# A change to a kernel

A Trainium2 kernel in Tile for eight cores. Each change is traced through the code before it is run; then its result is given, and at the end why.

## The inputs

From the reference program:

~~~python
kernel_name = 'mk_xattn_ffn_d1_seqx_r4_b990bf'
~~~

The reference program's inputs, by name, type and shape, before any split over the cores:

~~~text
x: bfloat16 [4, 512, 512]
ctx_2048: bfloat16 [4, 1024, 512]
L0_xattn_Wq: bfloat16 [512, 512]
L0_xattn_Wg: bfloat16 [512, 512]
L0_xattn_bg: bfloat16 [512]
L0_xattn_Wkv: bfloat16 [1024, 512]
L0_xattn_Wo: bfloat16 [512, 512]
L0_ffn_Wr: bfloat16 [512, 8]
L0_ffn_We: bfloat16 [8, 512, 512]
L0_ffn_be: bfloat16 [8, 512]
~~~

## The kernel

This version passes the check below.

~~~python
from concourse import bass, mybir
BF = mybir.dt.bfloat16
F32 = mybir.dt.float32
AF = mybir.ActivationFunctionType
ALU = mybir.AluOpType
def input_shard_spec():
    return {
        "x": (("core_a", "core_b"), "hbm", None),
        "ctx_2048": (("core_a", "core_b"), "hbm", None),
    }
def kernel(tc, ins, outs):
    nc = tc.nc
    out = outs[0]
    x, ctx = ins["x"], ins["ctx_2048"]
    Wq, Wg, bg = ins["L0_xattn_Wq"], ins["L0_xattn_Wg"], ins["L0_xattn_bg"]
    Wkv, Wo = ins["L0_xattn_Wkv"], ins["L0_xattn_Wo"]
    Wr, We, be = ins["L0_ffn_Wr"], ins["L0_ffn_We"], ins["L0_ffn_be"]
    groups = [list(range(8))]
    pid = nc.vector.partition_id()
    with (
        tc.sbuf_pool(name="const", bufs=1) as cp,
        tc.sbuf_pool(name="work", bufs=2) as wp,
        tc.psum_pool(name="ps", bufs=4) as pp,
    ):
        ctx_sb = cp.tile([128, 4, 512], BF, name="ctx_sb")
        wkv_sb = cp.tile([128, 8, 512], BF, name="wkv_sb")
        x_sb = cp.tile([128, 2, 512], BF, name="x_sb")
        wq_sb = cp.tile([128, 4, 512], BF, name="wq_sb")
        wg_sb = cp.tile([128, 4, 512], BF, name="wg_sb")
        wo_sb = cp.tile([128, 4, 512], BF, name="wo_sb")
        we_sb = [cp.tile([128, 4, 512], BF, name=f"we_sb{e}") for e in range(8)]
        wr_sb = cp.tile([128, 4, 8], BF, name="wr_sb")
        be_sb = cp.tile([8, 512], BF, name="be_sb")
        bg4 = cp.tile([4, 128], BF, name="bg4")
        def rows(ap, n):
            return ap.rearrange("(j p) d -> p j d", p=128)
        ctx_r = ctx[0].rearrange("(j p) d -> p j d", p=128)
        wkv_r = Wkv.rearrange("(j p) d -> p j d", p=128)
        for j in range(4):
            nc.sync.dma_start(out=wkv_sb[:, j, :], in_=wkv_r[:, j, :])
            nc.scalar.dma_start(out=ctx_sb[:, j, :], in_=ctx_r[:, j, :])
        nc.sync.dma_start(out=wkv_sb[:, 4:6, :], in_=wkv_r[:, 4:6, :])
        nc.sync.dma_start(out=wkv_sb[:, 6:8, :], in_=wkv_r[:, 6:8, :])
        nc.sync.dma_start(out=x_sb[:], in_=x[0].rearrange("(j p) d -> p j d", p=128))
        nc.sync.dma_start(out=wq_sb[:], in_=rows(Wq, 4))
        nc.sync.dma_start(out=wg_sb[:], in_=rows(Wg, 4))
        nc.sync.dma_start(out=bg4[:], in_=bg.rearrange("(g p) -> g p", p=128))
        nc.sync.dma_start(out=wo_sb[:], in_=rows(Wo, 4))
        nc.sync.dma_start(out=wr_sb[:], in_=Wr.rearrange("(j p) e -> p j e", p=128))
        nc.sync.dma_start(out=be_sb[:], in_=be[:, :])
        for e in range(8):
            nc.sync.dma_start(out=we_sb[e][:], in_=We[e].rearrange("(j p) f -> p j f", p=128))
        ident = cp.tile([128, 128], BF, name="ident")
        ones = cp.tile([128, 128], BF, name="ones")
        mhalf = cp.tile([128, 2], F32, name="mhalf")
        nc.vector.memset(ones[:], 1.0)
        nc.vector.memset(mhalf[:], -0.5)
        nc.gpsimd.affine_select(
            out=ident[:], in_=ones[:], compare_op=ALU.is_equal, fill=0.0, base=0,
            pattern=[[-1, 128]], channel_multiplier=1,
        )
        def T(dst_list, name):
            pass
        ecount = [0]
        def evac(dst, src):
            if ecount[0] % 2 == 0:
                nc.vector.tensor_copy(out=dst, in_=src)
            else:
                nc.scalar.copy(out=dst, in_=src)
            ecount[0] += 1
        def transpose_w(w_nat, ot0, wT):
            for d2 in range(2):
                ps = pp.tile([128, 2, 512], BF, tag="tp", bufs=2, name="tp_ps")
                for dd in range(2):
                    dt = d2 * 2 + dd
                    for ot in range(4):
                        nc.tensor.transpose(
                            ps[:, dd, ot * 128 : ot * 128 + 128],
                            w_nat[:, ot0 + ot, dt * 128 : dt * 128 + 128],
                            ident[:],
                        )
                evac(wT[:, 2 * d2 : 2 * d2 + 2, :], ps[:])
        def transpose_rows(src, dst):
            ps = pp.tile([128, 4, 128], BF, tag="tp", bufs=2, name="tp_ps")
            for dt in range(4):
                nc.tensor.transpose(ps[:, dt, :], src[:, dt * 128 : dt * 128 + 128], ident[:])
            evac(dst, ps[:])
        wkT = cp.tile([128, 4, 512], BF, name="wkT")
        wvT = cp.tile([128, 4, 512], BF, name="wvT")
        ctxT = [cp.tile([128, 4, 128], BF, name=f"ctxT{s}") for s in range(4)]
        transpose_w(wkv_sb, 0, wkT)
        transpose_rows(ctx_sb[:, 0, :], ctxT[0][:])
        transpose_w(wkv_sb, 4, wvT)
        for s in range(1, 4):
            transpose_rows(ctx_sb[:, s, :], ctxT[s][:])
        kvps = [pp.tile([128, 2, 129], F32, tag=f"kv{i}", bufs=1, name=f"kvps{i}") for i in range(2)]
        for s in range(4):
            kp = pp.tile([128, 512], F32, tag="mm", name="kp")
            for dt in range(4):
                nc.tensor.matmul(kp[:], lhsT=ctxT[s][:, dt, :], rhs=wkT[:, dt, :], start=dt == 0, stop=dt == 3)
            ek = wp.tile([128, 512], BF, name="ek")
            nc.scalar.activation(ek[:], kp[:], AF.Exp)
            rk = wp.tile([128, 512], BF, name="rk")
            nc.vector.tensor_scalar(out=rk[:], in0=ek[:], scalar1=1.0, scalar2=None, op0=ALU.min)
            kf = wp.tile([128, 512], BF, name="kf")
            nc.vector.scalar_tensor_tensor(out=kf[:], in0=kp[:], scalar=0.0, in1=rk[:], op0=ALU.max, op1=ALU.add)
            vp = pp.tile([128, 4, 128], F32, tag="mm", name="vp")
            for dt in range(4):
                nc.tensor.matmul(vp[:], lhsT=ctxT[s][:, dt, :], rhs=wvT[:, dt, :], start=dt == 0, stop=dt == 3)
            va = wp.tile([128, 4, 129], BF, name="va")
            nc.scalar.copy(out=va[:, :, 0:128], in_=vp[:])
            nc.gpsimd.memset(va[:, :, 128:129], 1.0)
            for g in range(4):
                nc.tensor.matmul(
                    kvps[g // 2][:, g % 2, :], lhsT=kf[:, g * 128 : g * 128 + 128], rhs=va[:, g, :],
                    start=(s == 0 and g % 2 == 0), stop=(s == 3), skip_group_check=True,
                )
        kvc = cp.tile([128, 4, 33], BF, name="kvc")
        for i in range(2):
            for j in range(4):
                p = slice(32 * j, 32 * j + 32)
                eng = nc.vector.tensor_copy if j % 2 else nc.scalar.copy
                eng(out=kvc[p, 2 * i : 2 * i + 2, 0:32], in_=kvps[i][p, :, 32 * j : 32 * j + 32])
            nc.vector.tensor_copy(out=kvc[:, 2 * i : 2 * i + 2, 32:33], in_=kvps[i][:, :, 128:129])
        kva = cp.tile([128, 8, 132], BF, name="kva")
        with tc.collective(replica_groups=groups, shared_outs=[kva[:]], sems=1) as cc:
            (recv,) = cc.sems
            inc = cc.remote_dma_broadcast_einops(
                kva[:], kvc[:].rearrange("p g e -> p (g e)"), remote_sem=recv, repeat="R p f -> S p R f")
            cc.wait_inc(recv, inc, acquire=[kva[:]])
        def layernorm(src, dst, n):
            st = wp.tile([128, 6], F32, name="bn_st")
            nc.vector.bn_stats(out=st[:], in_=src)
            mv = wp.tile([128, 2], F32, name="bn_mv")
            nc.vector.bn_aggr(out=mv[:], in_=st[:])
            ve = wp.tile([128, 1], F32, name="bn_ve")
            nc.gpsimd.tensor_scalar_add(ve[:], mv[:, 1:2], 1e-5)
            rs = wp.tile([128, 1], F32, name="bn_rs")
            nc.gpsimd.tensor_tensor(out=rs[:], in0=ve[:], in1=mhalf[:, 0:1], op=ALU.pow)
            nc.vector.tensor_scalar(out=dst, in0=src, scalar1=mv[:, 0:1], scalar2=rs[:], op0=ALU.subtract, op1=ALU.mult)
        xnT = cp.tile([128, 4, 256], BF, name="xnT")
        for t in range(2):
            xn = wp.tile([128, 512], BF, name="xn")
            layernorm(x_sb[:, t, :], xn[:], t)
            transpose_rows(xn[:], xnT[:, :, t * 128 : t * 128 + 128])
        wqT = cp.tile([128, 4, 512], BF, name="wqT")
        wgT = cp.tile([128, 4, 512], BF, name="wgT")
        woT = cp.tile([128, 4, 512], BF, name="woT")
        transpose_w(wq_sb, 0, wqT)
        transpose_w(wg_sb, 0, wgT)
        bgT = cp.tile([128, 4], F32, name="bgT")
        bps = pp.tile([128, 4], BF, tag="tp", bufs=2, name="bps")
        nc.tensor.transpose(bps[:], bg4[:], ident[0:4, 0:4])
        nc.scalar.mul(bgT[:], bps[:], 0.5)
        qf = cp.tile([128, 4, 256], BF, name="qf")
        th = cp.tile([128, 4, 256], BF, name="th")
        for g2 in range(2):
            qp = pp.tile([128, 2, 256], F32, tag="mm", name="qp")
            for gg in range(2):
                g = g2 * 2 + gg
                for dt in range(4):
                    nc.tensor.matmul(qp[:, gg, :], lhsT=wqT[:, dt, g * 128 : g * 128 + 128], rhs=xnT[:, dt, :], start=dt == 0, stop=dt == 3)
            eq = wp.tile([128, 2, 256], BF, name="eq")
            nc.scalar.activation(eq[:], qp[:], AF.Exp)
            rq = wp.tile([128, 2, 256], BF, name="rq")
            nc.vector.tensor_scalar(out=rq[:], in0=eq[:], scalar1=1.0, scalar2=None, op0=ALU.min)
            nc.vector.scalar_tensor_tensor(out=qf[:, 2 * g2 : 2 * g2 + 2, :], in0=qp[:], scalar=0.0, in1=rq[:], op0=ALU.max, op1=ALU.add)
        for g2 in range(2):
            gp = pp.tile([128, 2, 256], F32, tag="mm", name="gp")
            for gg in range(2):
                g = g2 * 2 + gg
                for dt in range(4):
                    nc.tensor.matmul(gp[:, gg, :], lhsT=wgT[:, dt, g * 128 : g * 128 + 128], rhs=xnT[:, dt, :], start=dt == 0, stop=dt == 3)
                nc.scalar.activation(th[:, g, :], gp[:, gg, :], AF.Tanh, bias=bgT[:, g : g + 1], scale=0.5)
        transpose_w(wo_sb, 0, woT)
        bd = cp.tile([128, 4, 128], BF, name="bd")
        ksc = cp.tile([128, 64], BF, name="ksc")
        nc.gpsimd.memset(bd[:], 0.0)
        nc.gpsimd.memset(ksc[:], 0.0)
        kvs = cp.tile([128, 4, 33], BF, name="kvs")
        pair = (pid // 2) * 2
        nc.vector.tensor_tensor(
            out=kvs[:].rearrange("p g e -> p (g e)"), in0=kva[:, bass.ds(pair, 1), :].rearrange("p o f -> p (o f)"),
            in1=kva[:, bass.ds(pair + 1, 1), :].rearrange("p o f -> p (o f)"), op=ALU.add)
        for j in range(4):
            p = slice(32 * j, 32 * j + 32)
            nc.vector.tensor_copy(out=bd[p, :, 32 * j : 32 * j + 32], in_=kvs[p, :, 0:32])
            nc.vector.tensor_copy(
                out=ksc[p, j : j + 61 : 20], in_=kvs[p, :, 32:33].rearrange("p g o -> p (g o)"))
        dn = pp.tile([128, 2, 16], F32, tag="mm", name="dn")
        for t in range(2):
            for g in range(4):
                nc.tensor.matmul(dn[:, t, :], lhsT=qf[:, g, t * 128 : t * 128 + 128], rhs=ksc[:, g * 16 : g * 16 + 16], start=g == 0, stop=g == 3)
        de = wp.tile([128, 32], F32, name="de")
        nc.vector.tensor_scalar(out=de[:], in0=dn[:].rearrange("p t h -> p (t h)"), scalar1=1e-6, scalar2=2.0, op0=ALU.add, op1=ALU.mult)
        zr = wp.tile([128, 32], F32, name="zr")
        nc.vector.reciprocal(out=zr[:], in_=de[:])
        zx = wp.tile([128, 32, 32], BF, name="zx")
        nc.vector.tensor_copy(out=zx[:], in_=zr[:].unsqueeze(2).to_broadcast([128, 32, 32]))
        agT = cp.tile([128, 4, 256], BF, name="agT")
        for g2 in range(2):
            num = pp.tile([128, 2, 256], F32, tag="mm", name="num")
            zb = pp.tile([128, 2, 256], F32, tag="mm", name="zb")
            for gg in range(2):
                g = g2 * 2 + gg
                nc.tensor.matmul(num[:, gg, :], lhsT=bd[:, g, :], rhs=qf[:, g, :], start=True, stop=True)
            for gg in range(2):
                g = g2 * 2 + gg
                for t in range(2):
                    nc.tensor.matmul(zb[:, gg, t * 128 : t * 128 + 128], lhsT=zx[:, t * 16 + 4 * g : t * 16 + 4 * g + 4, :], rhs=ident[:], start=True, stop=True)
            tg = wp.tile([128, 2, 256], F32, name="tg")
            nc.vector.scalar_tensor_tensor(out=tg[:], in0=th[:, 2 * g2 : 2 * g2 + 2, :], scalar=1.0, in1=num[:], op0=ALU.add, op1=ALU.mult)
            nc.vector.tensor_tensor(out=agT[:, 2 * g2 : 2 * g2 + 2, :], in0=tg[:], in1=zb[:], op=ALU.mult)
        res = cp.tile([128, 2, 512], BF, name="res")
        for t in range(2):
            op = pp.tile([128, 512], F32, tag="mm", name="op")
            for g in range(4):
                nc.tensor.matmul(op[:], lhsT=agT[:, g, t * 128 : t * 128 + 128], rhs=woT[:, g, :], start=g == 0, stop=g == 3)
            x1 = wp.tile([128, 512], F32, name="x1")
            nc.vector.tensor_tensor(out=x1[:], in0=op[:], in1=x_sb[:, t, :], op=ALU.add)
            xn2 = wp.tile([128, 512], BF, name="xn2")
            layernorm(x1[:], xn2[:], t)
            x2T = wp.tile([128, 4, 128], BF, name="x2T")
            transpose_rows(xn2[:], x2T[:])
            lg = pp.tile([128, 8], F32, tag="mm", name="lg")
            for dt in range(4):
                nc.tensor.matmul(lg[:], lhsT=x2T[:, dt, :], rhs=wr_sb[:, dt, :], start=dt == 0, stop=dt == 3)
            m8 = wp.tile([128, 8], F32, name="m8")
            nc.vector.max(out=m8[:], in_=lg[:])
            nm = wp.tile([128, 1], F32, name="nm")
            nc.vector.tensor_scalar(out=nm[:], in0=m8[:, 0:1], scalar1=-1.0, scalar2=None, op0=ALU.mult)
            ex = wp.tile([128, 8], F32, name="ex")
            nc.scalar.activation(ex[:], lg[:], AF.Exp, bias=nm[:], scale=1.0)
            ge = wp.tile([128, 8], F32, name="ge")
            sm = wp.tile([128, 1], F32, name="sm")
            nc.vector.scalar_tensor_tensor(out=ge[:], in0=lg[:], scalar=m8[:, 1:2], in1=ex[:], op0=ALU.is_ge, op1=ALU.mult, accum_out=sm[:])
            rsm = wp.tile([128, 1], F32, name="rsm")
            nc.vector.reciprocal(out=rsm[:], in_=sm[:])
            gt = wp.tile([128, 8], F32, name="gt")
            nc.vector.tensor_scalar(out=gt[:], in0=ge[:], scalar1=rsm[:], scalar2=None, op0=ALU.mult)
            gb = wp.tile([128, 8], BF, name="gb")
            nc.vector.tensor_copy(out=gb[:], in_=gt[:])
            gtp = pp.tile([8, 128], BF, tag="tp", bufs=2, name="gtp")
            nc.tensor.transpose(gtp[:], gb[:], ident[:])
            gT = wp.tile([8, 128], BF, name="gT")
            nc.scalar.copy(out=gT[:], in_=gtp[:])
            bp = pp.tile([128, 512], F32, tag="mm", name="bp")
            nc.tensor.matmul(bp[:], lhsT=gT[:], rhs=be_sb[:], start=True, stop=True)
            acc = wp.tile([128, 512], F32, name="acc", bufs=3)
            nc.vector.tensor_tensor(out=acc[:], in0=bp[:], in1=x1[:], op=ALU.add)
            for e in range(8):
                ep = pp.tile([128, 512], F32, tag="mm", name="ep")
                for dt in range(4):
                    nc.tensor.matmul(ep[:], lhsT=x2T[:, dt, :], rhs=we_sb[e][:, dt, :], start=dt == 0, stop=dt == 3)
                dst = res[:, t, :] if e == 7 else None
                if e < 7:
                    nacc = wp.tile([128, 512], F32, name="acc", bufs=3)
                    dst = nacc[:]
                nc.vector.scalar_tensor_tensor(out=dst, in0=ep[:], scalar=gt[:, e : e + 1], in1=acc[:], op0=ALU.mult, op1=ALU.add)
                if e < 7:
                    acc = nacc
        allr = cp.tile([128, 8, 1024], BF, name="allr")
        with tc.collective(replica_groups=groups, shared_outs=[allr[:]], sems=1) as cc:
            (recv,) = cc.sems
            inc = cc.remote_dma_broadcast_einops(
                allr[:], res[:].rearrange("p t f -> p (t f)"), remote_sem=recv, repeat="R p f -> S p R f")
            cc.wait_inc(recv, inc, acquire=[allr[:]])
        o_r = out.rearrange("b (h t p) f -> p (b h) t f", h=2, t=2, p=128)
        for r in range(8):
            eng = nc.sync if r % 2 else nc.scalar
            eng.dma_start(out=o_r[:, r], in_=allr[:, r, :].rearrange("p (t f) -> p t f", t=2))
~~~

## The check

Each version is built for the chip and then run in the instruction-level simulator with its race detector on. The run must end, and the outputs must be finite and agree with the reference within bounds. A version can fail by a data race, a semaphore race, a deadlock, NaN or inf, wrong values, a read of memory that it has not written, or a refusal by the build. The simulator fills memory that was never written with NaN and refuses most reads of bytes that still belong to an earlier tile. Tile gives a tile its slot at its first write; tiles of one tag take their slots in the order in which the code first writes them, while other ready work may be reordered; a deadlock over slots is found when the kernel is built. The race detector takes semaphore waits and drains, with what follows from them, as order. Queue order serves between TensorE's matmuls and transposes, except in the row-tile case below; on another engine it does not order a compute instruction's write after an earlier compute instruction's read, whatever the distance. It also counts as data races, when nothing orders them, two engines on one PSUM bank and 32-partition quadrant, reads included; two matmuls from different row tiles of one tiling mode into one bank and quadrant; and two Pool instructions in which different Q7 cores both read or both write the same 16 partitions, the cores being counted from each operand's start partition. A wait on an engine's compute instruction covers its earlier compute instructions. Most reads of SBUF or PSUM bytes last written under another tensor's name are refused, padding included.

## Change 1, to the kernel above

~~~diff
--- before.py
+++ after.py
@@ -1,4 +1,9 @@
 from concourse import bass, mybir
+from concourse.libnrt import (
+    PhysicalAddress,
+    get_dma_mask_from_physical,
+    logical_to_physical_core_id,
+)
 BF = mybir.dt.bfloat16
 F32 = mybir.dt.float32
 AF = mybir.ActivationFunctionType
@@ -16,12 +21,16 @@
     Wkv, Wo = ins["L0_xattn_Wkv"], ins["L0_xattn_Wo"]
     Wr, We, be = ins["L0_ffn_Wr"], ins["L0_ffn_We"], ins["L0_ffn_be"]
     groups = [list(range(8))]
-    pid = nc.vector.partition_id()
+    pid = nc.partition_id()
     with (
         tc.sbuf_pool(name="const", bufs=1) as cp,
         tc.sbuf_pool(name="work", bufs=2) as wp,
         tc.psum_pool(name="ps", bufs=4) as pp,
     ):
+        def mm_tile(shape, name):
+            return pp.tile(shape, F32, tag="mm", bufs=4, name=name)
+        def tp_tile(shape, name, dt=BF):
+            return pp.tile(shape, dt, tag="tp", bufs=2, name=name)
         ctx_sb = cp.tile([128, 4, 512], BF, name="ctx_sb")
         wkv_sb = cp.tile([128, 8, 512], BF, name="wkv_sb")
         x_sb = cp.tile([128, 2, 512], BF, name="x_sb")
@@ -32,95 +41,112 @@
         wr_sb = cp.tile([128, 4, 8], BF, name="wr_sb")
         be_sb = cp.tile([8, 512], BF, name="be_sb")
         bg4 = cp.tile([4, 128], BF, name="bg4")
-        def rows(ap, n):
+        def rows(ap):
             return ap.rearrange("(j p) d -> p j d", p=128)
-        ctx_r = ctx[0].rearrange("(j p) d -> p j d", p=128)
-        wkv_r = Wkv.rearrange("(j p) d -> p j d", p=128)
-        for j in range(4):
-            nc.sync.dma_start(out=wkv_sb[:, j, :], in_=wkv_r[:, j, :])
-            nc.scalar.dma_start(out=ctx_sb[:, j, :], in_=ctx_r[:, j, :])
-        nc.sync.dma_start(out=wkv_sb[:, 4:6, :], in_=wkv_r[:, 4:6, :])
-        nc.sync.dma_start(out=wkv_sb[:, 6:8, :], in_=wkv_r[:, 6:8, :])
-        nc.sync.dma_start(out=x_sb[:], in_=x[0].rearrange("(j p) d -> p j d", p=128))
-        nc.sync.dma_start(out=wq_sb[:], in_=rows(Wq, 4))
-        nc.sync.dma_start(out=wg_sb[:], in_=rows(Wg, 4))
-        nc.sync.dma_start(out=bg4[:], in_=bg.rearrange("(g p) -> g p", p=128))
-        nc.sync.dma_start(out=wo_sb[:], in_=rows(Wo, 4))
-        nc.sync.dma_start(out=wr_sb[:], in_=Wr.rearrange("(j p) e -> p j e", p=128))
-        nc.sync.dma_start(out=be_sb[:], in_=be[:, :])
-        for e in range(8):
-            nc.sync.dma_start(out=we_sb[e][:], in_=We[e].rearrange("(j p) f -> p j f", p=128))
+        ctx_r, wkv_r = rows(ctx[0]), rows(Wkv)
+        with tc.high_priority():
+            nc.sync.dma_start(out=wkv_sb[:, 0:2, :], in_=wkv_r[:, 0:2, :])
+            nc.scalar.dma_start(out=ctx_sb[:, 0, :], in_=ctx_r[:, 0, :])
+            nc.sync.dma_start(out=wkv_sb[:, 2:4, :], in_=wkv_r[:, 2:4, :])
+            nc.scalar.dma_start(out=ctx_sb[:, 1, :], in_=ctx_r[:, 1, :])
+            nc.sync.dma_start(out=wkv_sb[:, 4:6, :], in_=wkv_r[:, 4:6, :])
+            nc.sync.dma_start(out=wkv_sb[:, 6:8, :], in_=wkv_r[:, 6:8, :])
+            nc.sync.dma_start(out=ctx_sb[:, 2:4, :], in_=ctx_r[:, 2:4, :])
+            nc.sync.dma_start(out=x_sb[:], in_=rows(x[0]))
+            nc.sync.dma_start(out=wq_sb[:], in_=rows(Wq))
+            nc.sync.dma_start(out=wg_sb[:], in_=rows(Wg))
+            nc.sync.dma_start(out=bg4[:], in_=bg.rearrange("(g p) -> g p", p=128))
+            nc.sync.dma_start(out=wo_sb[:], in_=rows(Wo))
+            nc.sync.dma_start(out=wr_sb[:], in_=rows(Wr))
+            nc.sync.dma_start(out=be_sb[:], in_=be[:, :])
+            for e in range(8):
+                nc.sync.dma_start(out=we_sb[e][:], in_=rows(We[e]))
         ident = cp.tile([128, 128], BF, name="ident")
         ones = cp.tile([128, 128], BF, name="ones")
-        mhalf = cp.tile([128, 2], F32, name="mhalf")
+        mhalf = cp.tile([128, 1], F32, name="mhalf")
         nc.vector.memset(ones[:], 1.0)
         nc.vector.memset(mhalf[:], -0.5)
         nc.gpsimd.affine_select(
             out=ident[:], in_=ones[:], compare_op=ALU.is_equal, fill=0.0, base=0,
             pattern=[[-1, 128]], channel_multiplier=1,
         )
-        def T(dst_list, name):
-            pass
-        ecount = [0]
-        def evac(dst, src):
-            if ecount[0] % 2 == 0:
+        bd = cp.tile([128, 4, 128], BF, name="bd")
+        ksc = cp.tile([128, 64], BF, name="ksc")
+        nc.vector.memset(bd[:], 0.0)
+        nc.vector.memset(ksc[:], 0.0)
+        va = [cp.tile([128, 4, 129], BF, name=f"va{s}") for s in range(4)]
+        for s in range(4):
+            nc.gpsimd.memset(va[s][:, :, 128:129], 1.0)
+        def evac(eng, dst, src):
+            if eng == "v":
                 nc.vector.tensor_copy(out=dst, in_=src)
             else:
                 nc.scalar.copy(out=dst, in_=src)
-            ecount[0] += 1
-        def transpose_w(w_nat, ot0, wT):
+        def transpose_w(w_nat, ot0, wT, engs):
             for d2 in range(2):
-                ps = pp.tile([128, 2, 512], BF, tag="tp", bufs=2, name="tp_ps")
-                for dd in range(2):
-                    dt = d2 * 2 + dd
-                    for ot in range(4):
+                ps = tp_tile([128, 2, 512], "tp_ps")
+                for ot in range(4):
+                    for dd in range(2):
+                        dt = d2 * 2 + dd
                         nc.tensor.transpose(
                             ps[:, dd, ot * 128 : ot * 128 + 128],
                             w_nat[:, ot0 + ot, dt * 128 : dt * 128 + 128],
                             ident[:],
                         )
-                evac(wT[:, 2 * d2 : 2 * d2 + 2, :], ps[:])
-        def transpose_rows(src, dst):
-            ps = pp.tile([128, 4, 128], BF, tag="tp", bufs=2, name="tp_ps")
+                evac(engs[d2], wT[:, 2 * d2 : 2 * d2 + 2, :], ps[:])
+        def transpose_rows(src, dst, eng):
+            ps = tp_tile([128, 4, 128], "tp_ps")
             for dt in range(4):
                 nc.tensor.transpose(ps[:, dt, :], src[:, dt * 128 : dt * 128 + 128], ident[:])
-            evac(dst, ps[:])
+            evac(eng, dst, ps[:])
         wkT = cp.tile([128, 4, 512], BF, name="wkT")
         wvT = cp.tile([128, 4, 512], BF, name="wvT")
         ctxT = [cp.tile([128, 4, 128], BF, name=f"ctxT{s}") for s in range(4)]
-        transpose_w(wkv_sb, 0, wkT)
-        transpose_rows(ctx_sb[:, 0, :], ctxT[0][:])
-        transpose_w(wkv_sb, 4, wvT)
-        for s in range(1, 4):
-            transpose_rows(ctx_sb[:, s, :], ctxT[s][:])
-        kvps = [pp.tile([128, 2, 129], F32, tag=f"kv{i}", bufs=1, name=f"kvps{i}") for i in range(2)]
-        for s in range(4):
-            kp = pp.tile([128, 512], F32, tag="mm", name="kp")
+        kvps = [pp.tile([128, 2, 129], F32, tag="kvo", bufs=2, name=f"kvps{i}") for i in range(2)]
+        def k_tile(s):
+            kp = mm_tile([128, 512], "kp")
             for dt in range(4):
                 nc.tensor.matmul(kp[:], lhsT=ctxT[s][:, dt, :], rhs=wkT[:, dt, :], start=dt == 0, stop=dt == 3)
             ek = wp.tile([128, 512], BF, name="ek")
             nc.scalar.activation(ek[:], kp[:], AF.Exp)
             rk = wp.tile([128, 512], BF, name="rk")
             nc.vector.tensor_scalar(out=rk[:], in0=ek[:], scalar1=1.0, scalar2=None, op0=ALU.min)
-            kf = wp.tile([128, 512], BF, name="kf")
+            kf = wp.tile([128, 512], BF, name="kf", bufs=4)
             nc.vector.scalar_tensor_tensor(out=kf[:], in0=kp[:], scalar=0.0, in1=rk[:], op0=ALU.max, op1=ALU.add)
-            vp = pp.tile([128, 4, 128], F32, tag="mm", name="vp")
+            return kf
+        def v_tile(s):
+            vp = mm_tile([128, 4, 128], "vp")
             for dt in range(4):
                 nc.tensor.matmul(vp[:], lhsT=ctxT[s][:, dt, :], rhs=wvT[:, dt, :], start=dt == 0, stop=dt == 3)
-            va = wp.tile([128, 4, 129], BF, name="va")
-            nc.scalar.copy(out=va[:, :, 0:128], in_=vp[:])
-            nc.gpsimd.memset(va[:, :, 128:129], 1.0)
+            nc.scalar.copy(out=va[s][:, :, 0:128], in_=vp[:])
+        def kv_acc(s, kf):
             for g in range(4):
                 nc.tensor.matmul(
-                    kvps[g // 2][:, g % 2, :], lhsT=kf[:, g * 128 : g * 128 + 128], rhs=va[:, g, :],
+                    kvps[g // 2][:, g % 2, :], lhsT=kf[:, g * 128 : g * 128 + 128], rhs=va[s][:, g, :],
                     start=(s == 0 and g % 2 == 0), stop=(s == 3), skip_group_check=True,
                 )
+        transpose_w(wkv_sb, 0, wkT, "va")
+        transpose_rows(ctx_sb[:, 0, :], ctxT[0][:], "v")
+        transpose_rows(ctx_sb[:, 1, :], ctxT[1][:], "a")
+        kfs = [k_tile(0), k_tile(1)]
+        transpose_w(wkv_sb, 4, wvT, "va")
+        transpose_rows(ctx_sb[:, 2, :], ctxT[2][:], "v")
+        transpose_rows(ctx_sb[:, 3, :], ctxT[3][:], "v")
+        v_tile(0)
+        v_tile(1)
+        kfs.append(k_tile(2))
+        kv_acc(0, kfs[0])
+        v_tile(2)
+        kv_acc(1, kfs[1])
+        kfs.append(k_tile(3))
+        v_tile(3)
+        kv_acc(2, kfs[2])
+        kv_acc(3, kfs[3])
         kvc = cp.tile([128, 4, 33], BF, name="kvc")
         for i in range(2):
             for j in range(4):
                 p = slice(32 * j, 32 * j + 32)
-                eng = nc.vector.tensor_copy if j % 2 else nc.scalar.copy
-                eng(out=kvc[p, 2 * i : 2 * i + 2, 0:32], in_=kvps[i][p, :, 32 * j : 32 * j + 32])
+                nc.vector.tensor_copy(out=kvc[p, 2 * i : 2 * i + 2, 0:32], in_=kvps[i][p, :, 32 * j : 32 * j + 32])
             nc.vector.tensor_copy(out=kvc[:, 2 * i : 2 * i + 2, 32:33], in_=kvps[i][:, :, 128:129])
         kva = cp.tile([128, 8, 132], BF, name="kva")
         with tc.collective(replica_groups=groups, shared_outs=[kva[:]], sems=1) as cc:
@@ -128,34 +154,37 @@
             inc = cc.remote_dma_broadcast_einops(
                 kva[:], kvc[:].rearrange("p g e -> p (g e)"), remote_sem=recv, repeat="R p f -> S p R f")
             cc.wait_inc(recv, inc, acquire=[kva[:]])
-        def layernorm(src, dst, n):
+        def stats(src):
             st = wp.tile([128, 6], F32, name="bn_st")
             nc.vector.bn_stats(out=st[:], in_=src)
             mv = wp.tile([128, 2], F32, name="bn_mv")
             nc.vector.bn_aggr(out=mv[:], in_=st[:])
+            return mv
+        def rstd(mv):
             ve = wp.tile([128, 1], F32, name="bn_ve")
             nc.gpsimd.tensor_scalar_add(ve[:], mv[:, 1:2], 1e-5)
             rs = wp.tile([128, 1], F32, name="bn_rs")
-            nc.gpsimd.tensor_tensor(out=rs[:], in0=ve[:], in1=mhalf[:, 0:1], op=ALU.pow)
-            nc.vector.tensor_scalar(out=dst, in0=src, scalar1=mv[:, 0:1], scalar2=rs[:], op0=ALU.subtract, op1=ALU.mult)
+            nc.gpsimd.tensor_tensor(out=rs[:], in0=ve[:], in1=mhalf[:], op=ALU.pow)
+            return rs
         xnT = cp.tile([128, 4, 256], BF, name="xnT")
         for t in range(2):
             xn = wp.tile([128, 512], BF, name="xn")
-            layernorm(x_sb[:, t, :], xn[:], t)
-            transpose_rows(xn[:], xnT[:, :, t * 128 : t * 128 + 128])
+            mv = stats(x_sb[:, t, :])
+            rs = rstd(mv)
+            nc.vector.tensor_scalar(out=xn[:], in0=x_sb[:, t, :], scalar1=mv[:, 0:1], scalar2=rs[:], op0=ALU.subtract, op1=ALU.mult)
+            transpose_rows(xn[:], xnT[:, :, t * 128 : t * 128 + 128], "a")
         wqT = cp.tile([128, 4, 512], BF, name="wqT")
         wgT = cp.tile([128, 4, 512], BF, name="wgT")
         woT = cp.tile([128, 4, 512], BF, name="woT")
-        transpose_w(wq_sb, 0, wqT)
-        transpose_w(wg_sb, 0, wgT)
+        transpose_w(wq_sb, 0, wqT, "va")
         bgT = cp.tile([128, 4], F32, name="bgT")
-        bps = pp.tile([128, 4], BF, tag="tp", bufs=2, name="bps")
+        bps = tp_tile([128, 4], "bps")
         nc.tensor.transpose(bps[:], bg4[:], ident[0:4, 0:4])
         nc.scalar.mul(bgT[:], bps[:], 0.5)
         qf = cp.tile([128, 4, 256], BF, name="qf")
         th = cp.tile([128, 4, 256], BF, name="th")
         for g2 in range(2):
-            qp = pp.tile([128, 2, 256], F32, tag="mm", name="qp")
+            qp = mm_tile([128, 2, 256], "qp")
             for gg in range(2):
                 g = g2 * 2 + gg
                 for dt in range(4):
@@ -165,18 +194,14 @@
             rq = wp.tile([128, 2, 256], BF, name="rq")
             nc.vector.tensor_scalar(out=rq[:], in0=eq[:], scalar1=1.0, scalar2=None, op0=ALU.min)
             nc.vector.scalar_tensor_tensor(out=qf[:, 2 * g2 : 2 * g2 + 2, :], in0=qp[:], scalar=0.0, in1=rq[:], op0=ALU.max, op1=ALU.add)
+        transpose_w(wg_sb, 0, wgT, "va")
         for g2 in range(2):
-            gp = pp.tile([128, 2, 256], F32, tag="mm", name="gp")
+            gp = mm_tile([128, 2, 256], "gp")
             for gg in range(2):
                 g = g2 * 2 + gg
                 for dt in range(4):
                     nc.tensor.matmul(gp[:, gg, :], lhsT=wgT[:, dt, g * 128 : g * 128 + 128], rhs=xnT[:, dt, :], start=dt == 0, stop=dt == 3)
                 nc.scalar.activation(th[:, g, :], gp[:, gg, :], AF.Tanh, bias=bgT[:, g : g + 1], scale=0.5)
-        transpose_w(wo_sb, 0, woT)
-        bd = cp.tile([128, 4, 128], BF, name="bd")
-        ksc = cp.tile([128, 64], BF, name="ksc")
-        nc.gpsimd.memset(bd[:], 0.0)
-        nc.gpsimd.memset(ksc[:], 0.0)
         kvs = cp.tile([128, 4, 33], BF, name="kvs")
         pair = (pid // 2) * 2
         nc.vector.tensor_tensor(
@@ -184,88 +209,120 @@
             in1=kva[:, bass.ds(pair + 1, 1), :].rearrange("p o f -> p (o f)"), op=ALU.add)
         for j in range(4):
             p = slice(32 * j, 32 * j + 32)
-            nc.vector.tensor_copy(out=bd[p, :, 32 * j : 32 * j + 32], in_=kvs[p, :, 0:32])
             nc.vector.tensor_copy(
                 out=ksc[p, j : j + 61 : 20], in_=kvs[p, :, 32:33].rearrange("p g o -> p (g o)"))
-        dn = pp.tile([128, 2, 16], F32, tag="mm", name="dn")
+        for j in range(4):
+            p = slice(32 * j, 32 * j + 32)
+            nc.vector.tensor_copy(out=bd[p, :, 32 * j : 32 * j + 32], in_=kvs[p, :, 0:32])
+        agT = [cp.tile([128, 4, 128], BF, name=f"agT{t}") for t in range(2)]
+        dn = mm_tile([128, 2, 16], "dn")
         for t in range(2):
             for g in range(4):
                 nc.tensor.matmul(dn[:, t, :], lhsT=qf[:, g, t * 128 : t * 128 + 128], rhs=ksc[:, g * 16 : g * 16 + 16], start=g == 0, stop=g == 3)
         de = wp.tile([128, 32], F32, name="de")
         nc.vector.tensor_scalar(out=de[:], in0=dn[:].rearrange("p t h -> p (t h)"), scalar1=1e-6, scalar2=2.0, op0=ALU.add, op1=ALU.mult)
-        zr = wp.tile([128, 32], F32, name="zr")
-        nc.vector.reciprocal(out=zr[:], in_=de[:])
-        zx = wp.tile([128, 32, 32], BF, name="zx")
-        nc.vector.tensor_copy(out=zx[:], in_=zr[:].unsqueeze(2).to_broadcast([128, 32, 32]))
-        agT = cp.tile([128, 4, 256], BF, name="agT")
-        for g2 in range(2):
-            num = pp.tile([128, 2, 256], F32, tag="mm", name="num")
-            zb = pp.tile([128, 2, 256], F32, tag="mm", name="zb")
-            for gg in range(2):
-                g = g2 * 2 + gg
-                nc.tensor.matmul(num[:, gg, :], lhsT=bd[:, g, :], rhs=qf[:, g, :], start=True, stop=True)
-            for gg in range(2):
-                g = g2 * 2 + gg
-                for t in range(2):
-                    nc.tensor.matmul(zb[:, gg, t * 128 : t * 128 + 128], lhsT=zx[:, t * 16 + 4 * g : t * 16 + 4 * g + 4, :], rhs=ident[:], start=True, stop=True)
-            tg = wp.tile([128, 2, 256], F32, name="tg")
-            nc.vector.scalar_tensor_tensor(out=tg[:], in0=th[:, 2 * g2 : 2 * g2 + 2, :], scalar=1.0, in1=num[:], op0=ALU.add, op1=ALU.mult)
-            nc.vector.tensor_tensor(out=agT[:, 2 * g2 : 2 * g2 + 2, :], in0=tg[:], in1=zb[:], op=ALU.mult)
-        res = cp.tile([128, 2, 512], BF, name="res")
+        zr = wp.tile([128, 32], BF, name="zr")
+        with nc.allow_low_precision("z is a matmul operand"):
+            nc.vector.reciprocal(out=zr[:], in_=de[:])
         for t in range(2):
-            op = pp.tile([128, 512], F32, tag="mm", name="op")
-            for g in range(4):
-                nc.tensor.matmul(op[:], lhsT=agT[:, g, t * 128 : t * 128 + 128], rhs=woT[:, g, :], start=g == 0, stop=g == 3)
-            x1 = wp.tile([128, 512], F32, name="x1")
-            nc.vector.tensor_tensor(out=x1[:], in0=op[:], in1=x_sb[:, t, :], op=ALU.add)
-            xn2 = wp.tile([128, 512], BF, name="xn2")
-            layernorm(x1[:], xn2[:], t)
+            ts = slice(t * 128, t * 128 + 128)
+            num = mm_tile([128, 4, 128], "num")
+            zb = mm_tile([128, 4, 128], "zb")
+            for g in range(4):
+                nc.tensor.matmul(num[:, g, :], lhsT=bd[:, g, :], rhs=qf[:, g, ts], start=True, stop=True)
+            for g in range(4):
+                zl = zr[:, t * 16 + 4 * g : t * 16 + 4 * g + 4].unsqueeze(2).to_broadcast([128, 4, 32])
+                nc.tensor.matmul(zb[:, g, :], lhsT=zl, rhs=ident[:], start=True, stop=True)
+            tg = wp.tile([128, 4, 128], F32, name="tg")
+            nc.vector.scalar_tensor_tensor(out=tg[:], in0=th[:, :, ts], scalar=1.0, in1=num[:], op0=ALU.add, op1=ALU.mult)
+            nc.vector.tensor_tensor(out=agT[t][:], in0=tg[:], in1=zb[:], op=ALU.mult)
+        transpose_w(wo_sb, 0, woT, "aa")
+        ops, x2Ts, gts, accs = [], [], [], []
+        for t in range(2):
+            op = pp.tile([128, 512], F32, tag="kvo", bufs=2, name="op")
+            nc.tensor.matmul(op[:], lhsT=ident[:], rhs=x_sb[:, t, :], start=True, stop=False, skip_group_check=True)
+            for g in range(4):
+                nc.tensor.matmul(op[:], lhsT=agT[t][:, g, :], rhs=woT[:, g, :], start=False, stop=g == 3, skip_group_check=True)
+            mv = stats(op[:])
+            hi = wp.tile([128, 512], BF, name="hi")
+            nc.vector.tensor_scalar(out=hi[:], in0=op[:], scalar1=mv[:, 0:1], scalar2=None, op0=ALU.subtract)
+            rs = rstd(mv)
             x2T = wp.tile([128, 4, 128], BF, name="x2T")
-            transpose_rows(xn2[:], x2T[:])
-            lg = pp.tile([128, 8], F32, tag="mm", name="lg")
-            for dt in range(4):
-                nc.tensor.matmul(lg[:], lhsT=x2T[:, dt, :], rhs=wr_sb[:, dt, :], start=dt == 0, stop=dt == 3)
+            transpose_rows(hi[:], x2T[:], "a")
+            lo = wp.tile([128, 512], BF, name="lo")
+            nc.vector.scalar_tensor_tensor(out=lo[:], in0=op[:], scalar=mv[:, 0:1], in1=hi[:], op0=ALU.subtract, op1=ALU.subtract)
+            loT = wp.tile([128, 4, 128], BF, name="loT")
+            transpose_rows(lo[:], loT[:], "a")
+            lg = tp_tile([128, 8], "lg", F32)
+            for dt in range(4):
+                nc.tensor.matmul(lg[:], lhsT=x2T[:, dt, :], rhs=wr_sb[:, dt, :], start=dt == 0, stop=False)
+            for dt in range(4):
+                nc.tensor.matmul(lg[:], lhsT=loT[:, dt, :], rhs=wr_sb[:, dt, :], start=False, stop=dt == 3)
+            ls = wp.tile([128, 8], F32, name="ls")
+            nc.vector.tensor_scalar(out=ls[:], in0=lg[:], scalar1=rs[:], scalar2=None, op0=ALU.mult)
             m8 = wp.tile([128, 8], F32, name="m8")
-            nc.vector.max(out=m8[:], in_=lg[:])
+            nc.vector.max(out=m8[:], in_=ls[:])
             nm = wp.tile([128, 1], F32, name="nm")
-            nc.vector.tensor_scalar(out=nm[:], in0=m8[:, 0:1], scalar1=-1.0, scalar2=None, op0=ALU.mult)
+            nc.gpsimd.tensor_scalar(out=nm[:], in0=m8[:, 0:1], scalar1=-1.0, scalar2=0.0, op0=ALU.mult, op1=ALU.add)
             ex = wp.tile([128, 8], F32, name="ex")
-            nc.scalar.activation(ex[:], lg[:], AF.Exp, bias=nm[:], scale=1.0)
+            nc.scalar.activation(ex[:], ls[:], AF.Exp, bias=nm[:], scale=1.0)
             ge = wp.tile([128, 8], F32, name="ge")
             sm = wp.tile([128, 1], F32, name="sm")
-            nc.vector.scalar_tensor_tensor(out=ge[:], in0=lg[:], scalar=m8[:, 1:2], in1=ex[:], op0=ALU.is_ge, op1=ALU.mult, accum_out=sm[:])
+            nc.vector.scalar_tensor_tensor(out=ge[:], in0=ls[:], scalar=m8[:, 1:2], in1=ex[:], op0=ALU.is_ge, op1=ALU.mult, accum_out=sm[:])
             rsm = wp.tile([128, 1], F32, name="rsm")
             nc.vector.reciprocal(out=rsm[:], in_=sm[:])
             gt = wp.tile([128, 8], F32, name="gt")
-            nc.vector.tensor_scalar(out=gt[:], in0=ge[:], scalar1=rsm[:], scalar2=None, op0=ALU.mult)
+            nc.vector.tensor_scalar(out=gt[:], in0=ge[:], scalar1=rsm[:], scalar2=rs[:], op0=ALU.mult, op1=ALU.mult)
             gb = wp.tile([128, 8], BF, name="gb")
-            nc.vector.tensor_copy(out=gb[:], in_=gt[:])
-            gtp = pp.tile([8, 128], BF, tag="tp", bufs=2, name="gtp")
+            nc.vector.tensor_scalar(out=gb[:], in0=ge[:], scalar1=rsm[:], scalar2=None, op0=ALU.mult)
+            gtp = tp_tile([8, 128], "gtp")
             nc.tensor.transpose(gtp[:], gb[:], ident[:])
             gT = wp.tile([8, 128], BF, name="gT")
             nc.scalar.copy(out=gT[:], in_=gtp[:])
-            bp = pp.tile([128, 512], F32, tag="mm", name="bp")
-            nc.tensor.matmul(bp[:], lhsT=gT[:], rhs=be_sb[:], start=True, stop=True)
-            acc = wp.tile([128, 512], F32, name="acc", bufs=3)
-            nc.vector.tensor_tensor(out=acc[:], in0=bp[:], in1=x1[:], op=ALU.add)
+            nc.tensor.matmul(op[:], lhsT=gT[:], rhs=be_sb[:], start=False, stop=True, skip_group_check=True)
+            acc = wp.tile([128, 512], F32, name="acc0")
+            nc.scalar.copy(out=acc[:], in_=op[:])
+            x2Ts.append(x2T)
+            gts.append(gt)
+            accs.append(acc)
+        res = [cp.tile([128, 512], BF, name="res0"), cp.tile([128, 256], BF, name="res1"), cp.tile([128, 256], BF, name="res2")]
+        chunks = [(0, 0, 512), (1, 0, 256), (1, 256, 256)]
+        for c, (t, f0, n) in enumerate(chunks):
+            acc = accs[t][:, f0 : f0 + n]
             for e in range(8):
-                ep = pp.tile([128, 512], F32, tag="mm", name="ep")
+                ep = mm_tile([128, n], "ep")
                 for dt in range(4):
-                    nc.tensor.matmul(ep[:], lhsT=x2T[:, dt, :], rhs=we_sb[e][:, dt, :], start=dt == 0, stop=dt == 3)
-                dst = res[:, t, :] if e == 7 else None
+                    nc.tensor.matmul(ep[:], lhsT=x2Ts[t][:, dt, :], rhs=we_sb[e][:, dt, f0 : f0 + n], start=dt == 0, stop=dt == 3)
                 if e < 7:
-                    nacc = wp.tile([128, 512], F32, name="acc", bufs=3)
+                    nacc = wp.tile([128, n], F32, name=f"acc{n}", bufs=3)
                     dst = nacc[:]
-                nc.vector.scalar_tensor_tensor(out=dst, in0=ep[:], scalar=gt[:, e : e + 1], in1=acc[:], op0=ALU.mult, op1=ALU.add)
-                if e < 7:
-                    acc = nacc
-        allr = cp.tile([128, 8, 1024], BF, name="allr")
-        with tc.collective(replica_groups=groups, shared_outs=[allr[:]], sems=1) as cc:
-            (recv,) = cc.sems
-            inc = cc.remote_dma_broadcast_einops(
-                allr[:], res[:].rearrange("p t f -> p (t f)"), remote_sem=recv, repeat="R p f -> S p R f")
-            cc.wait_inc(recv, inc, acquire=[allr[:]])
+                else:
+                    dst = res[c][:]
+                nc.vector.scalar_tensor_tensor(out=dst, in0=ep[:], scalar=gts[t][:, e : e + 1], in1=acc, op0=ALU.mult, op1=ALU.add)
+                acc = dst
+        allr = [cp.tile([128, 7, n], BF, name=f"allr{c}") for c, (t, f0, n) in enumerate(chunks)]
+        with tc.collective(replica_groups=groups, shared_outs=[a[:] for a in allr], sems=3) as cc:
+            for arm in tc.SwitchCoreId([mybir.EngineType.Pool], n=512):
+                rank = arm.logical % 8
+                root = logical_to_physical_core_id(arm.logical - rank, arm.node_id_4, trn_type="TRN2")
+                pa = PhysicalAddress.from_phys(root, node_id=arm.node_id_4)
+                if rank:
+                    mask = get_dma_mask_from_physical(arm.pa.phys, root)
+                    for c in range(3):
+                        cc.remote_dma(allr[c][:, rank - 1, :], res[c][:], remote_sem=cc.sems[c],
+                                      pid=pa.pnc, routing_id=pa.rid, dma_engine_mask=mask)
+                else:
+                    cc.wait_entry_barrier(synchronizes=[a[:] for a in allr])
+                    masks = [
+                        get_dma_mask_from_physical(
+                            logical_to_physical_core_id(arm.logical + r, arm.node_id_4, trn_type="TRN2"), root)
+                        for r in range(1, 8)
+                    ]
+                    tot = sum(bin(m).count("1") for m in masks)
+                    for c in range(3):
+                        cc.wait_inc(cc.sems[c], tot, acquire=[allr[c][:]])
         o_r = out.rearrange("b (h t p) f -> p (b h) t f", h=2, t=2, p=128)
-        for r in range(8):
-            eng = nc.sync if r % 2 else nc.scalar
-            eng.dma_start(out=o_r[:, r], in_=allr[:, r, :].rearrange("p (t f) -> p t f", t=2))
+        with tc.If(pid == 0):
+            for c, (t, f0, n) in enumerate(chunks):
+                nc.sync.dma_start(out=o_r[:, 0, t, f0 : f0 + n], in_=res[c][:])
+                nc.sync.dma_start(out=o_r[:, 1:8, t, f0 : f0 + n], in_=allr[c][:])
~~~

### Trace

1. Hunks in order.
- Imports: three `libnrt` helpers.
- `pid` now comes from `nc.partition_id()`; `mm_tile` (4 slots) and `tp_tile` (2 slots) are added.
- Loads: merged slices under `tc.high_priority()`.
- Constants: `bd`, `ksc` and the ones column of four `va` tiles move to the start. `evac` names its engine.
- K/V: `kvps` uses tag `kvo` with bufs=2; the loop becomes `k_tile`, `v_tile`, `kv_acc`; `kf` gets 4 slots.
- Layernorm splits into `stats` and `rstd`.
- Attention: `zr` is BF and is broadcast as `lhsT`; `num` and `zb` are per token tile; `agT` becomes two tiles.
- FFN: `op` (tag `kvo`) accumulates x, attention and expert bias; hi/lo split; `rs` is folded into the gates.
- Experts: three chunks, accumulators `acc512` and `acc256`.
- End: a gather to rank 0 through `SwitchCoreId`, with stores under `tc.If(pid == 0)`.

2. Loads. Is every slice of `wkv_sb` and `ctx_sb` still written? wkv: 0:2, 2:4, 4:6, 6:8. ctx: 0, 1, 2:4. All eight and all four rows are covered. `rows(Wr)` and `rows(We[e])` use the same split into `p j d`. Closed.

3. PSUM space. mm 4 + tp 2 + kvo 2 = 8 banks. The largest tp tile is [128, 2, 512] BF, 2048 bytes; the largest mm tile is 512 F32, 2048 bytes; `op` is 2048 bytes. It fits exactly.

4. K/V order. Slots of mm: kp0, kp1, vp0, vp1, kp2, vp2, kp3, vp3. kp2 takes kp0's slot, which is free once kf0 has been computed. kf0 to kf3 have four slots. `ek` and `rk` are consumed within each `k_tile`. Nothing waits on a later tile. `kv_acc(0)` has start on g=0 and g=2, the first matmul in each bank. The g=1 matmul has no start, finds its bits clear and overwrites, one of the two idioms that the Trainium skill's PSUM page gives for groups sharing a bank. For s=1..3 the bits are set and it adds. `va[s]` has column 128 from Pool and 0:128 from ScalarE, so all 129 columns are written before the read.

5. Transpose slots. Order: wk (2), ctx0, ctx1, wv (2), ctx2, ctx3, xn (2), wq (2), bps, wg (2), wo (2), then per t: hi, lo, lg, gtp. Each is evacuated by one instruction needing no later tp tile. For lg, dependencies are x2T and loT, both evacuated earlier; its slot returns when `ls` is written, and gtp depends on `ls`, not the reverse. No cycle. The bf16 transposes have even unit-step runs (128 or 4), so pairs land aligned.

6. Does the zeroing of `bd` and `ksc` still precede the copies? VectorE memsets and copies touch the same tiles, so Tile tracks the write after write. `ksc[p, j : j + 61 : 20]` gives columns j, 20+j, 40+j, 60+j, i.e. 16g + 4g + j: head 4g+j in group g. This matches `ksc[:, g * 16 : g * 16 + 16]`.

7. `zl` takes 4 columns of `zr` and repeats each 32 times: 128 stationary columns, BF, with a step of 0 in a free dim. Is that legal? The partition dim still steps one row; later dims are element steps, and bf16 matches `ident`. For t=1, g=3, columns are 28..31 of 32, in range. Result: zb[m, n] = z of head m//32 for token n, the same as the former `zx` copy. `zr` is rounded to BF where `zx` was, so the precision matches. The reciprocal's BF output sits under `allow_low_precision`.

8. `num` for t: lhsT `bd[:, g, :]`, rhs `qf[:, g, ts]`, 128 columns, each start=True on its own columns. A later start clears bits, not data, and nothing accumulates later, so g=0 stays intact. `tg` has one PSUM input (`num`) and the product has one (`zb`). num0, zb0, num1, zb1 fill four mm slots; earlier qp, gp and dn are released by their readers.

9. `op`: matmul of `ident` with `x_sb[:, t, :]`, start=True, gives x exactly; four `woT` matmuls add. VectorE reads follow, then the bias matmul with start=False. Are the bits still set? Only TensorE changes them, and the only start in that bank is the first matmul, as the tile owns the bank. So the bias adds onto x1. VectorE and ScalarE reads leave bits alone. The reads `stats`, `hi`, `lo` precede it through lo → loT → lg → ls → gb → gT. The bias matmul has K=8 against K=128 before it; the same gT chain puts completed work between them, so row tiles cannot overlap. op0 and op1 take the two kvo slots after both kvps have been copied to kvc, which needs nothing of op.

10. FFN values. hi = bf16(x1 - mean), lo = (x1 - mean) - hi; logits = rs·(hi+lo)·Wr, which equals the normalized logits to about bf16 weight precision, better than before. Expert sum uses hi only with gate `ge·rsm·rs`; the bias uses `ge·rsm` without rs. Both correct. `rsm` and `rs` are both F32 pointer scalars. The `lo` instruction has one PSUM tensor. `nm` runs on Pool from SBUF `m8`, no PSUM operand. Pool instructions all start at partition 0, so cores keep their own partitions.

11. Work slots. `bn_mv` and `bn_rs` each are written four times over two slots; x's are consumed by xn. `gt`, `x2T`, `acc0` live for t=0,1: two slots each, no third write. Chunk 0: acc512 nacc e=0..6 over three slots, each read once by the next. Chunks 1 and 2 share acc256, 14 tiles over three slots, same chain. `res[c]` is written at e=7: shapes 512, 256, 256 agree with n. No cycle; SBUF growth is small.

12. Gather indices. Rank r writes `allr[c][:, r - 1, :]`, r=1 → 0, r=4 → 3, r=7 → 6. Stores: `o_r[:, 0, ...]` from `res[c]` and `o_r[:, 1:8, ...]` from 7 rows. All rows, both t and all f are covered: t=0 0:512; t=1 0:256 and 256:512.

13. Semaphore arithmetic. Each chunk has its own `cc.sems[c]`, receiving seven DMAs. The root waits for `tot`, the sum of bits over seven masks from the same helper that each sender uses with the same two physical ids. If each mask engine posts one increment, only all seven complete the sum, so no partial set can meet the wait. Whether the builder's unit is one per mask bit is not printed.

14. Can a sender write before the root is ready? The root calls `wait_entry_barrier(synchronizes=...)`; senders have only `cc.remote_dma`. What that call waits on is not printed, though `shared_outs` names allr. Non-root arms hold no increment wait and read no allr: the reads sit inside `tc.If(pid == 0)`. On the root, `acquire=[allr[c][:]]` precedes those reads.

15. Does leaving `out` unwritten on cores 1 to 7 matter? The removed loop stored the full output everywhere; the new one stores it on core 0. The printed lines do not say which core's output is compared. This is the main residual risk, with the If on a register common to all engines as a lesser one.

16. Weighing: no fault is certain on the printed lines. The riskiest new access is the root's store of `allr[c]`, closed by `cc.wait_inc(cc.sems[c], tot, acquire=[allr[c][:]])`; the bias matmul into `op` is closed by the preserved bits. The forecast is a pass; the doubts are the unseen rules of the collective.

Verdict before the run: it passes the check (chance of passing: 77 in 100).

### Result

The version was refused by the build.

~~~text
AssertionError: matmul: the stationary operand (lhsT) lowers to [[32, 128], [1, 4], [0, 32]], which must be a [K, M] pattern with exactly one free dimension (got 3 dims including the partition dim); slice or rearrange lhsT so its free dims merge (the compiler back end: "RHS AP can only have one free dimension")
~~~

## Trying a fix

The message refuses a stationary operand that lowers to `[[32, 128], [1, 4], [0, 32]]`: `zr` has rows of 32 elements over 128 partitions, and `zl` takes 4 columns and repeats each 32 times with step 0. Steps 1 and 0 cannot merge, so two free dimensions remain where lhsT may have one. Change 1 set this off by replacing the tile `zx` with `.to_broadcast([128, 4, 32])` used directly in `lhsT=zl`; step 7 checked the partition dim but not the count of free dims. The repair can supply the repeated values in memory. A BF tile `zx` of [128, 32, 32] does: its 4 by 32 slice has steps 32 and 1, which merge into 128. Every other printed lhsT and transpose input has one contiguous free run.

~~~diff
--- before.py
+++ after.py
@@ -225,4 +225,6 @@
         with nc.allow_low_precision("z is a matmul operand"):
             nc.vector.reciprocal(out=zr[:], in_=de[:])
+        zx = wp.tile([128, 32, 32], BF, name="zx")
+        nc.vector.tensor_copy(out=zx[:], in_=zr[:].unsqueeze(2).to_broadcast([128, 32, 32]))
         for t in range(2):
             ts = slice(t * 128, t * 128 + 128)
@@ -232,5 +234,5 @@
                 nc.tensor.matmul(num[:, g, :], lhsT=bd[:, g, :], rhs=qf[:, g, ts], start=True, stop=True)
             for g in range(4):
-                zl = zr[:, t * 16 + 4 * g : t * 16 + 4 * g + 4].unsqueeze(2).to_broadcast([128, 4, 32])
+                zl = zx[:, t * 16 + 4 * g : t * 16 + 4 * g + 4, :]
                 nc.tensor.matmul(zb[:, g, :], lhsT=zl, rhs=ident[:], start=True, stop=True)
             tg = wp.tile([128, 4, 128], F32, name="tg")
~~~

The slice of `zx` is the operand form that the kernel before the change already built, and its values equal those of the refused broadcast. The tile costs 2 KiB per partition in each of two slots, no PSUM, and adds no wait cycle. The build stopped before the gather was judged, so the entry barrier, the sum `tot`, the conditional stores and the unwritten `out` on cores 1 to 7 remain the risks; a pass is still more likely. Chance of passing: 77 in 100.

The patched version passed the check.

The pass confirms that the refused operand was the only fault the check finds, and that the merged slice of `zx` is accepted with correct values; the patched version was not run on a chip. The patch cures the fault for the check. It gives up one part of the change, the operand read straight from `zr`: a VectorE copy stands again between `reciprocal` and the `zb` matmuls. No other printed place needs mending.

## Why change 1 failed

The deciding rule comes from the build's message: a matmul's `lhsT` may have exactly one free dimension after merging. Two free dims of count above 1 merge only where the outer step equals the inner step times the inner count; here 0 × 32 is 0, and the outer step is 1. The SBUF page's general layout of several step and count pairs is wider than this operand's rule. Before the change, the copy into memory protected these lines.

On a chip. The build refuses this version, so no program exists and nothing reaches a chip.

The trace in hindsight. Step 7 went wrong. It closed its question with "The partition dim still steps one row; later dims are element steps, and bf16 matches `ident`." That assumes that any number of later dims is accepted in `lhsT`. The removed `zx` copy was the visible sign: step 7 compared its values and rounding, not its layout.

Step 16's "no fault is certain" falls with it. Step 15's doubt about cores 1 to 7 was no fault: the patched version keeps `tc.If(pid == 0)` and passes. The doubts of steps 13 and 14 were no fault either: the patched version keeps the masks, the sends and the entry barrier. `cc.wait_inc` itself executes nothing by default; it is the root's later reads and writes of the `acquire=` buffers that wait for the count. Step 10's "better than before" was not measured.

To carry over. Where a change gives a matmul's stationary operand a new view, such as a broadcast in place of a tile in memory, write out its [step, count] pairs and check that the free dims merge into one; a step-0 inner dim under a step-1 dim does not.
